# A change to a kernel

A Trainium2 kernel in Tile for eight cores. Each change is traced through the code before it is run; then its result is given, and at the end why.

## The inputs

From the reference program:

~~~python
kernel_name = 'mk_adaln_d1_jaxref_r8_b8add2'
~~~

The reference program's inputs, by name, type and shape, before any split over the cores:

~~~text
L0_attn_x: bfloat16 [8, 512, 128]
L0_attn_W_in: bfloat16 [256, 128]
L0_attn_conv_w: bfloat16 [128, 3]
L0_attn_W_x: bfloat16 [96, 128]
L0_attn_W_dt: bfloat16 [128, 64]
L0_attn_b_dt: bfloat16 [128]
L0_attn_A_log: bfloat16 [128, 16]
L0_attn_D_param: bfloat16 [128]
L0_attn_W_C: bfloat16 [128, 16]
L0_attn_W_out: bfloat16 [128, 128]
L0_ffn_gate_w: bfloat16 [2, 128]
L0_ffn_w1: bfloat16 [2, 128, 512]
L0_ffn_b1: bfloat16 [2, 512]
L0_ffn_w2: bfloat16 [2, 512, 128]
L0_ffn_b2: bfloat16 [2, 128]
L0_ffn_sw1: bfloat16 [128, 512]
L0_ffn_sb1: bfloat16 [512]
L0_ffn_sw2: bfloat16 [512, 128]
L0_ffn_sb2: bfloat16 [128]
L0_c: bfloat16 [8, 128]
L0_wmod: bfloat16 [128, 768]
~~~

## The kernel

This version passes the check below.

~~~python
from contextlib import ExitStack
from concourse import bass, mybir
F32 = mybir.dt.float32
BF16 = mybir.dt.bfloat16
AF = mybir.ActivationFunctionType
ALU = mybir.AluOpType
ET = mybir.EngineType
T, D, N, R, H = 512, 128, 16, 64, 512
Q = T // 2
HT = T // 2
LN_EPS = 1e-5
DT_EPS = 1e-5
CE = 1.0 + DT_EPS
CLAMP = 9.0e18
LEN = (128, 64, 64)
Q0 = (0, 128, 192)
TILES = ((0, 1), (2,), (3,))
FFN = [8, 9, 10, 11, 0, 1, 2, 3, 4, 5, 6, 7]
BANKS = (
    "pbp0 pv01 B02 pp10 pp12 B11 pC0 pf0_0 pf0_1 pf0_4 pf0_5 pf0_8 pf1_5 pf2_1 pf2_4",
    "pdt1 pe00 pv10 B21 pf0_6 pf0_10 pf1_1 pt2 pg2 pf2_3",
    "pxc0 pdt0 pp00 B01 pv02 pe03 pe10 pe12 pfo2",
    "phT1 pxc1 puT0 pv03 B03 pe13 pC1 po0 pt0 pg0 pf0_3 pf0_7 pf0_9 pt1 pg1 pf1_3 pf2_0 pf2_5",
    "phT0 pbp1 pz0 pv00 pe01 pe02 B20 pp11 pb1 pf0_2 y2 pf1_2 po2",
    "pww pcomb pwo pwz puT1 pp01 pp03 pv13 pp13 pfo0 pf1_4",
    "pmod pwk y0 pz1 y1 pf0_11 po1 pf1_0",
    "B00 pp02 B10 pv11 pe11 pv12 pfo1 pf2_2 spin",
)
ORDER = """
spin@14 ln1_0@V c_exp@A c_silu@V rstd1_0@A ln1_1@V mod_mm@P cdiag@G xn_0@V mod@A wz_mm@P rstd1_1@A wk_mm@P
gates@V wkz@A hT_mm0@P tl0@A xn_1@V gdiag@G hEO_0@V spin@2 ww_mm@P hT_mm1@P wwT@V z_mm0@P hEO_1@V bdt@G wk@A
spin@1 comb_mm@P a_f@A dcol@G z_e0@A hn@V conv1@P adiag1@G comb@A z_mm1@P z_d0@V conv0@P sg_e1@A adiag2@G
z_e1@A wo_mm@P xs1@V sg_e0@A adiag0@G woTD@V spin@3 C_mm1@P tl1@A xs0@V bp_mm1@P dt_mm1@P gwn@G bp1@V woT@V
spin@1 dt_mm0@P dge12@G b1c_mm@P dgo12@V bp_mm0@P xsn@V dgo13@V dge11@G bp0@A dt_e0@A spin@2 C_mm0@P dgo01@V
gb@A dgo00@G dt_m0@V dt_e1@A C0@V dt_l0@A dge00@G dt_m1@V w2g21@V C1@A dt0@V dt_l1@A dgs0@G dgo02@G w2g00@V
b1c@A spin@12 pv02@P dtp0@V u0@V pv00@P w2g01@G dge02@V V02@A pp02@P dge01@V uT_mm0@P pv01@P V00@A dgs1@G
dt1@V pp00@P adiag3@G V01@A pp01@P uT0@V dtp1@V pe00@P Vu02@V Vu00@G A00@A pv03@P Vu01@V Bo02@P A02@A
dgo11@V pp11@P Bo01@P u1@V V03@A w2g10@G dgo03@V Bo00@P Bv00@P A11@A z_d1@V w2g11@G Bo03@P Vu03@V A01@A
yo0@P pe01@P S00@V dge03@G Bv01@P AE00@A pp03@P Bv02@P AE01@A dge13@G pv10@P S01@V A03@A yS00@P E00@G pe02@P
V10@A pv12@P uT_mm1@P AE02@A Bv03@P S02@V E01@G pe03@P uT1@A yE00@P AE03@A yS01@P pp13@P S03@V V12@A pp10@P
E02@G yE01@P A13@A yS02@P pv11@P A10@A Vu12@V pv13@P dge10@G E03@V yE02@P V11@A yS03@P Vu10@V I10@G V13@A
yE03@P Vu11@V b2g@G pe11@P ty0@V I11@G pp12@P AE11@A dgo10@G L2o0@P cz0@V w2g20@V po0@P A12@A yo1@P inj10@G
pe10@P x1m0@V gwb@G Bo10@P AE10@A x1a0@V Bv10@P Bo11@P I12@G bn0@V Vu13@G Bv11@P Bi10@P pe12@P S10@V pe13@P
rs0@A Bo12@P AE12@A I13@G Bv12@P Bo13@P inj11@G AE13@A Bv13@P xn20@V inj20@G Bi11@P yS10@P E10@G S11@V
Bi20@P pt0@P L2o1@P L2o2@P h20@A yE10@P S20@V inj21@G L10_0@P yS11@P E11@G R0_0@A pg0@P Bi21@P L10_1@P m00@V
L20_0@P L10_2@P R0_1@A E20@G S21@V yE11@P R0_2@A L10_7@P L20_1@P cz1@A L10_5@P R0_7@A L20_2@P yo2@P yS20@P
R0_5@A m10@G ty1@V L10_6@P E21@V po1@P L10_4@P R0_6@A L10_3@P x1m1@V yE20@P R0_4@A x1a1@V yS21@P R0_3@A
yE21@P bn1@V L10_8@P L10_11@P ty2@V L10_9@P rs1@A L10_10@P R0_8@V po2@P L20_3@P R0_9@A L20_4@P xn21@V
L20_5@P L20_6@P R0_10@A x1m2@V L20_7@P pt1@P L20_8@P R0_11@A x1a2@G L20_9@P h21@V L20_10@P L20_11@P bn2@V
pg1@P L11_0@P m01@V L11_1@P rs2@A res0@V L11_3@P m11@V R1_1@A L11_2@P bc0@G xn22@V L11_4@P R1_0@V R1_2@A
pt2@P L11_5@P R1_3@V R1_4@A L21_0@P L21_1@P h22@A R1_5@V L21_2@P L21_3@P L21_4@P pg2@P L21_5@P L12_1@P m02@V
L12_0@P res1@V m12@G R2_1@A L12_3@P R2_0@A L12_2@P bc1@G R2_3@V L12_4@P R2_2@A L12_5@P R2_4@A L22_0@P
L22_1@P R2_5@A L22_2@P L22_3@P L22_4@P L22_5@P res2@V bc2@G
""".split()
def input_shard_spec():
    cores = ("core_a", "core_b", "hbm")
    return {"L0_attn_x": (cores, None, None), "L0_c": (cores, None)}
def kernel(tc, ins, outs):
    nc = tc.nc
    out = outs[0]
    g = {k.replace("L0_", ""): v[tuple(slice(None) for _ in v.shape)] for k, v in ins.items()}
    units = {}
    def u(name, fn, eng, dur):
        units[name, eng] = fn
    with (
        ExitStack() as st_,
        tc.sbuf_pool(name="const", bufs=1) as cp,
        tc.psum_pool(name="ps", bufs=1) as pp_,
        tc.manual_schedule(engines={ET.PE, ET.Activation, ET.DVE, ET.Pool}),
    ):
        def ct(shape, dt=F32, name=None):
            return cp.tile(shape, dt, name=name)
        every = [ct([128 if ln == 128 else 64, 8, 2, D], BF16, f"every{ci}") for ci, ln in enumerate(LEN)]
        cc = st_.enter_context(
            tc.collective(replica_groups=[list(range(8))], shared_outs=[e[:] for e in every], sems=3))
        store = [pp_.tile([128, 512], F32, name=f"bank{k}") for k in range(8)]
        bank_of = {name: k for k, names in enumerate(BANKS) for name in names.split()}
        def P(name, dt=F32):
            ap = store[bank_of[name]][:]
            return ap if dt == F32 else ap.bitcast(dt)
        ww = ct([D, 2, 96], BF16, "ww")
        nc.gpsimd.memset(ww[:], 0.0)
        brow = ct([128, 3, H], BF16, "brow")
        b2 = ct([128, D], BF16, "b2")
        nc.scalar.preload_act_table_set("natural_log_exp_and_others")
        ones = ct([128, 256], BF16, "ones")
        nc.vector.memset(ones[:], 1.0)
        nc.vector.memset(brow[:], 0.0)
        nc.vector.memset(b2[:], 0.0)
        ident = ct([128, 128], BF16, "ident")
        def diag(o, src, nn):
            nc.gpsimd.affine_select(
                out=o, in_=src.unsqueeze(2).to_broadcast([128, nn, 128]), compare_op=ALU.is_equal,
                fill=0.0, base=0, pattern=[[0, nn], [-1, 128]], channel_multiplier=1,
            )
        nc.gpsimd.affine_select(
            out=ident[:], in_=ones[:, 0:128], compare_op=ALU.is_equal, fill=0.0, base=0,
            pattern=[[-1, 128]], channel_multiplier=1,
        )
        kc = ct([128, 3], F32, "kc")
        for i, v in enumerate((LN_EPS, 1.0, CE)):
            nc.vector.memset(kc[:, i : i + 1], v)
        hEO = ct([128, 2, Q + 2], BF16, "hEO")
        nc.vector.memset(hEO[:, 1, 0:1], 0.0)
        nc.vector.memset(hEO[:, 0, Q + 1 : Q + 2], 0.0)
        sel = ct([96, 17], BF16, "sel")
        nc.gpsimd.memset(sel[:, 16:17], 0.0)
        nc.gpsimd.memset(sel[64:80, 16:17], 1.0)
        nc.gpsimd.tensor_copy(sel[:, 0:16], ident[0:96, 64:80])
        A0 = ct([128, N, 128], F32, "A0")
        A1 = ct([128, 2, N, 64], F32, "A1")
        nc.gpsimd.memset(A0[:, :, 0:1], 0.0)
        cz = [ct([128, ln + 1], BF16, f"cz{ci}") for ci, ln in enumerate(LEN)]
        for t_ in cz:
            nc.gpsimd.memset(t_[:], 0.0)
        dtb = ct([128, 2, Q + 1], BF16, "dtb")
        nc.gpsimd.memset(dtb[:, :, Q : Q + 1], 0.0)
        load = nc.sync.dma_start
        x_sb = ct([128, 4, D], BF16, "x_sb")
        xin = g["attn_x"][0]
        load(out=x_sb[:, 0:2], in_=xin[0:HT].rearrange("(p j) d -> p j d", j=2))
        c_bf = ct([128, 1], BF16, "c_bf")
        load(out=c_bf[:], in_=g["c"].rearrange("a d -> d a"))
        load(out=x_sb[:, 2:4], in_=xin[HT:].rearrange("(i p) d -> p i d", p=128))
        wmod = ct([128, 6, D], BF16, "wmod")
        load(out=wmod[:], in_=g["wmod"].rearrange("c (k d) -> c k d", k=6))
        conv_w = ct([128, 3], BF16, "conv_w")
        load(out=conv_w[:], in_=g["attn_conv_w"])
        w_in = ct([128, 2, D], BF16, "w_in")
        load(out=w_in[:], in_=g["attn_W_in"].rearrange("(a e) d -> e a d", a=2))
        load(out=ww[:, 0, 0:R], in_=g["attn_W_dt"])
        w_x = ct([96, D], BF16, "w_x")
        load(out=w_x[:], in_=g["attn_W_x"])
        load(out=ww[:, 1, 80:96], in_=g["attn_W_C"])
        a_log = ct([D, N], BF16, "a_log")
        load(out=a_log[:], in_=g["attn_A_log"])
        colb = ct([128, 2], BF16, "colb")
        load(out=colb[:, 0:1], in_=g["attn_b_dt"].rearrange("(d a) -> d a", a=1))
        load(out=colb[:, 1:2], in_=g["attn_D_param"].rearrange("(d a) -> d a", a=1))
        w_out = ct([D, D], BF16, "w_out")
        load(out=w_out[:], in_=g["attn_W_out"])
        gw = ct([128, 2], BF16, "gw")
        load(out=gw[:], in_=g["ffn_gate_w"].rearrange("e d -> d e"))
        w1 = ct([D, 3, H], BF16, "w1")
        load(out=w1[:, 2, :], in_=g["ffn_sw1"])
        load(out=w1[:, 0:2, :], in_=g["ffn_w1"].rearrange("e d h -> d e h"))
        load(out=brow[0:1, 0:2], in_=g["ffn_b1"].rearrange("(a e) h -> a e h", a=1))
        load(out=brow[0:1, 2], in_=g["ffn_sb1"].rearrange("(a h) -> a h", a=1))
        w2 = ct([128, 12, D], BF16, "w2")
        load(out=w2[:, 8:12], in_=g["ffn_sw2"].rearrange("(c p) d -> p c d", p=128))
        load(out=w2[:, 0:8], in_=g["ffn_w2"].rearrange("e (c p) d -> p (e c) d", p=128))
        load(out=b2[0:2, :], in_=g["ffn_b2"])
        load(out=b2[2:3, :], in_=g["ffn_sb2"].rearrange("(a d) -> a d", a=1))
        def spin(n):
            for _ in range(n):
                nc.tensor.matmul(P("spin")[:, 0:256], ones[:, 0:128], ones[:, 0:256], start=True, stop=True)
        def mat(o, a, b, start=True, stop=True):
            nc.tensor.matmul(o, a, b, start=start, stop=stop)
        ec = ct([128, 1], F32, "ec")
        sc = ct([128, 1], BF16, "sc")
        mod = ct([128, 6], F32, "mod")
        c1 = ct([128, 2], F32, "c1")
        u("c_exp", lambda: nc.scalar.activation(ec[:], c_bf[:], AF.Exp, scale=-1.0), "A", 0.094)
        def f():
            nc.vector.tensor_scalar_add(ec[:], ec[:], 1.0)
            nc.vector.reciprocal(ec[:], ec[:])
            nc.vector.tensor_mul(sc[:], ec[:], c_bf[:])
        u("c_silu", f, "V", 0.45)
        st1 = ct([128, 4, 6], F32, "st1")
        mv1 = ct([128, 4, 2], F32, "mv1")
        rs1 = ct([128, 4], F32, "rs1")
        xn = ct([128, 4, D], BF16, "xn")
        for h in range(2):
            def f(h=h):
                for i in (2 * h, 2 * h + 1):
                    nc.vector.bn_stats(st1[:, i, :], x_sb[:, i, :])
                for i in (2 * h, 2 * h + 1):
                    nc.vector.bn_aggr(mv1[:, i, :], st1[:, i, :])
            u(f"ln1_{h}", f, "V", 0.6)
            def f(h=h):
                r = rs1[:, 2 * h : 2 * h + 2]
                nc.scalar.activation(r, mv1[:, 2 * h : 2 * h + 2, 1], AF.Ln, bias=kc[:, 0:1])
                nc.scalar.activation(r, r, AF.Exp, scale=-0.5)
            u(f"rstd1_{h}", f, "A", 0.43)
            def f(h=h):
                for i in (2 * h, 2 * h + 1):
                    nc.vector.tensor_scalar(
                        xn[:, i, :], x_sb[:, i, :], mv1[:, i, 0:1], rs1[:, i : i + 1], ALU.subtract, ALU.mult)
            u(f"xn_{h}", f, "V", 0.446)
        def f():
            for k in range(6):
                mat(P("pmod")[:, k : k + 1], wmod[:, k, :], sc[:])
        u("mod_mm", f, "P", 0.16)
        def f():
            nc.scalar.copy(mod[:], P("pmod")[:, 0:6])
            nc.scalar.activation(c1[:], P("pmod")[:, 1:6:3], AF.Identity, bias=kc[:, 1:2])
        u("mod", f, "A", 0.2)
        cdiag = ct([128, 3, 128], BF16, "cdiag")
        wk = ct([128, 4, 128], BF16, "wk")
        u("cdiag", lambda: diag(cdiag[:], conv_w[:], 3), "G", 0.465)
        def f():
            for k in range(3):
                mat(P("pwk")[:, k * 128 : (k + 1) * 128], w_in[:, 0, :], cdiag[:, k, :])
        u("wk_mm", f, "P", 0.33)
        u("wk", lambda: nc.scalar.activation(
            wk[:, 0:3].rearrange("p a b -> p (a b)"), P("pwk")[:, 0:384], AF.Copy, scale=0.5), "A", 0.371)
        u("wk", lambda: nc.vector.tensor_scalar_mul(wk[:, 0:3].rearrange("p a b -> p (a b)"), P("pwk")[:, 0:384], 0.5), "V", 0.465)
        u("tl0", lambda: nc.scalar.preload_act_table_set("exp_and_others"), "A", 1.283)
        u("tl1", lambda: nc.scalar.preload_act_table_set("natural_log_exp_and_others"), "A", 1.283)
        for h in range(2):
            def f(h=h):
                for i in range(2):
                    nc.tensor.transpose(P(f"phT{h}", BF16)[:, i * 128 : (i + 1) * 128], xn[:, 2 * h + i, :], ident[:])
            u(f"hT_mm{h}", f, "P", 0.21)
            pat = ("d (i p) -> d i p", "d (p i) -> d i p")[h]
            dst = hEO[:, :, 1 + 128 * h : 129 + 128 * h]
            u(f"hEO_{h}", lambda h=h, pat=pat, dst=dst: nc.vector.tensor_scalar(
                dst, P(f"phT{h}", BF16)[:, 0:HT].rearrange(pat, i=2), c1[:, 0:1], mod[:, 0:1], ALU.mult, ALU.add), "V", (0.319, 0.4)[h])
            u(f"hEO_{h}", lambda h=h, pat=pat, dst=dst: nc.scalar.activation(
                dst, P(f"phT{h}", BF16)[:, 0:HT].rearrange(pat, i=2), AF.Identity, scale=c1[:, 0:1], bias=mod[:, 0:1]), "A", 0.451)
        for h in range(2):
            def f(h=h):
                q0 = 128 * h
                taps = (((1, 0), (0, 1), (1, 1)), ((0, 1), (1, 1), (0, 2)))
                for i in range(2):
                    for k in range(3):
                        src, o = taps[i][k]
                        mat(P(f"pxc{h}")[:, i * 128 : (i + 1) * 128], wk[:, k, :], hEO[:, src, q0 + o : q0 + o + 128],
                            start=(k == 0), stop=(k == 2))
            u(f"conv{h}", f, "P", 0.34)
        wwT = ct([96, 256], BF16, "wwT")
        comb = ct([128, 273], BF16, "comb")
        def f():
            mat(P("pww")[0:96, 0:128], ww[:, 0, :], ident[:])
            mat(P("pww")[0:96, 128:256], ww[:, 1, :], ident[:])
        u("ww_mm", f, "P", 0.21)
        u("wwT", lambda: nc.vector.tensor_copy(wwT[:], P("pww")[0:96, 0:256]), "V", 0.331)
        u("wwT", lambda: nc.scalar.copy(wwT[:], P("pww")[0:96, 0:256]), "A", 0.264)
        def f():
            mat(P("pcomb")[:, 0:256], w_x[:], wwT[:])
            mat(P("pcomb")[:, 256:273], w_x[:], sel[:])
        u("comb_mm", f, "P", 0.22)
        u("comb", lambda: nc.vector.tensor_copy(comb[:], P("pcomb")[:, 0:273]), "V", 0.349)
        u("comb", lambda: nc.scalar.copy(comb[:], P("pcomb")[:, 0:273]), "A", 0.28)
        bdt2 = ct([128, 2], F32, "bdt2")
        dcol = ct([128, 1], F32, "dcol")
        def f():
            nc.gpsimd.tensor_copy(bdt2[:, 0:1], colb[:, 0:1])
            nc.gpsimd.tensor_scalar_add(bdt2[:, 1:2], colb[:, 0:1], DT_EPS)
        u("bdt", f, "G", 0.3)
        a_f = ct([128, N], F32, "a_f")
        adiag = ct([128, N, 128], BF16, "adiag")
        u("a_f", lambda: nc.scalar.activation(a_f[:], a_log[:], AF.Exp), "A", 0.107)
        for k in range(4):
            u(f"adiag{k}", lambda k=k: diag(adiag[:, 4 * k : 4 * k + 4], a_f[:, 4 * k : 4 * k + 4], 4), "G", 0.579)
        xs = ct([128, 2, Q], BF16, "xs")
        uu = ct([128, 2, Q], BF16, "uu")
        dtp = ct([128, Q], BF16, "dtp")
        sg = ct([128, 2, Q], F32, "sg")
        lt = ct([128, 2, Q], F32, "lt")
        uT = ct([128, 4, D], BF16, "uT")
        bp = ct([128, 4, 17], BF16, "bp")
        Csb = ct([128, 2, Q], BF16, "Csb")
        sz = ct([128, 4, D], F32, "sz")
        szf = sz[:].rearrange("p a b -> p (a b)")
        QS = [slice(0, 128), slice(128, 256)]
        def v3(ps):
            return ps[:, 0:HT].rearrange("d (i p) -> d i p", i=2)
        dgs = [ct([128, 128], BF16, f"dgs{h}") for h in range(2)]
        dgo = [[ct([128, 4, 128], BF16, f"dgo{h}{k}") for k in range(4)] for h in range(2)]
        dge = [[ct([128, 4, 128], BF16, f"dge{h}{k}") for k in range(4)] for h in range(2)]
        V = [[ct([128, 4, 128], BF16, f"V{h}{k}") for k in range(4)] for h in range(2)]
        AE = [ct([128, N, 128], BF16, f"AE{h}") for h in range(2)]
        inj = ct([128, N, 2], F32, "inj")
        injs = ct([128, 2, N], BF16, "injs")
        S = [ct([128, N, ln], BF16, f"S{ci}") for ci, ln in enumerate(LEN)]
        E = [ct([128, N, ln], BF16, f"E{ci}") for ci, ln in enumerate(LEN)]
        def half(h):
            qs = QS[h]
            s_, l_ = sg[:, :, qs], lt[:, :, qs]
            u(f"sg_e{h}", lambda: nc.scalar.activation(s_, v3(P(f"pxc{h}")), AF.Tanh), "A", 0.264)
            u(f"xs{h}", lambda: nc.vector.scalar_tensor_tensor(
                xs[:, :, qs], s_, 1.0, v3(P(f"pxc{h}")), ALU.add, ALU.mult), "V", 0.335)
            u(f"dt_mm{h}", lambda: mat(P(f"pdt{h}")[:, 0:HT], comb[:, 0:128], xs[:, :, qs]), "P", 0.131)
            def f():
                for i in range(2):
                    mat(P(f"pbp{h}")[:, i * 17 : (i + 1) * 17], xs[:, i, qs], comb[:, 256:273])
            u(f"bp_mm{h}", f, "P", 0.05)
            u(f"bp{h}", lambda: nc.vector.tensor_copy(
                bp[:, 2 * h : 2 * h + 2, :].rearrange("p a b -> p (a b)"), P(f"pbp{h}")[:, 0:34]), "V", 0.1)
            u(f"bp{h}", lambda: nc.scalar.copy(
                bp[:, 2 * h : 2 * h + 2, :].rearrange("p a b -> p (a b)"), P(f"pbp{h}")[:, 0:34]), "A", 0.08)
            u(f"dt_e{h}", lambda: nc.scalar.activation(l_, v3(P(f"pdt{h}")), AF.Exp, bias=bdt2[:, 0:1]), "A", 0.358)
            u(f"dt_m{h}", lambda: nc.vector.tensor_scalar_min(l_, l_, CLAMP), "V", 0.202)
            u(f"dt_m{h}", lambda: nc.gpsimd.tensor_scalar_min(l_, l_, CLAMP), "G", 0.81)
            u(f"dt_l{h}", lambda: nc.scalar.activation(l_, l_, AF.Ln, scale=CE, bias=kc[:, 2:3]), "A", 0.4)
            u(f"dt{h}", lambda: nc.vector.scalar_tensor_tensor(
                dtb[:, :, qs], v3(P(f"pdt{h}")), bdt2[:, 1:2], l_, ALU.add, ALU.max), "V", 0.396)
            u(f"u{h}", lambda: nc.vector.tensor_mul(uu[:, :, qs], dtb[:, :, qs], xs[:, :, qs]), "V", 0.202)
            u(f"dtp{h}", lambda: nc.vector.tensor_add(dtp[:, qs], dtb[:, 0, qs], dtb[:, 1, qs]), "V", 0.135)
            def f():
                for i in range(2):
                    nc.tensor.transpose(P(f"puT{h}", BF16)[:, i * 128 : (i + 1) * 128], uu[:, i, qs], ident[:])
            u(f"uT_mm{h}", f, "P", 0.135)
            u(f"uT{h}", lambda: nc.vector.tensor_copy(
                uT[:, 2 * h : 2 * h + 2, :].rearrange("p a b -> p (a b)"), P(f"puT{h}", BF16)[:, 0:HT]), "V", 0.198)
            u(f"uT{h}", lambda: nc.scalar.copy(
                uT[:, 2 * h : 2 * h + 2, :].rearrange("p a b -> p (a b)"), P(f"puT{h}", BF16)[:, 0:HT]), "A", 0.264)
            u(f"dgs{h}", lambda: diag(dgs[h][:].unsqueeze(1), bp[:, 2 * h, 16:17], 1), "G", 0.238)
        def prep(h, k):
            n0, q0 = 4 * k, 128 * h
            ns = slice(n0, n0 + 4)
            t = f"{h}{k}"
            for nm, dst, i in (("dgo", dgo, 1), ("dge", dge, 0)):
                u(f"{nm}{t}", lambda dst=dst, i=i: diag(dst[h][k][:], bp[:, 2 * h + i, ns], 4), "G", 0.579)
                u(f"{nm}{t}", lambda dst=dst, i=i: nc.vector.tensor_tensor(
                    dst[h][k][:], ident[:].unsqueeze(1).to_broadcast([128, 4, 128]),
                    bp[:, 2 * h + i, ns].unsqueeze(2).to_broadcast([128, 4, 128]), ALU.mult), "V", 0.335)
            u(f"pv{t}", lambda: mat(P(f"pv{t}")[:], dtb[:, 1, q0 : q0 + 128], adiag[:, ns, :]), "P", 0.263)
            u(f"V{t}", lambda: nc.scalar.activation(
                V[h][k][:].rearrange("p a b -> p (a b)"), P(f"pv{t}")[:], AF.Exp, scale=-1.0), "A", 0.478)
            for e, d_ in (("V", 0.335), ("G", 1.107)):
                u(f"Vu{t}", lambda e=e: (nc.vector if e == "V" else nc.gpsimd).tensor_tensor(
                    V[h][k][:], V[h][k][:], uT[:, 2 * h : 2 * h + 1, :].to_broadcast([128, 4, 128]), ALU.mult), e, d_)
            def f():
                for j in range(4):
                    mat(P(f"pp{t}")[:, j * 128 : (j + 1) * 128], adiag[:, n0 + j, :], dtp[:, q0 : q0 + 128])
            u(f"pp{t}", f, "P", 0.264)
            def f():
                p3 = P(f"pp{t}")[:].rearrange("d (n p) -> d n p", n=4)
                if h == 0:
                    nc.scalar.activation(A0[:, ns, 1:128], p3[:, :, 1:128], AF.Exp, scale=-1.0)
                else:
                    nc.scalar.activation(
                        A1[:, :, ns, :].rearrange("d c n q -> d n c q"), p3.rearrange("d n (c q) -> d n c q", c=2),
                        AF.Exp, scale=-1.0)
            u(f"A{t}", f, "A", (0.474, 0.478)[h])
            if h:
                def f():
                    nc.gpsimd.tensor_copy(inj[:, ns, :], A1[:, :, ns, 0].rearrange("d c n -> d n c"))
                    nc.gpsimd.memset(A1[:, :, ns, 0:1], 0.0)
                u(f"I{t}", f, "G", 0.25)
            def f():
                for j in range(4):
                    mat(P(f"pe{t}")[:, j * 128 : (j + 1) * 128], adiag[:, n0 + j, :], dtb[:, 0, q0 + 1 : q0 + 129])
            u(f"pe{t}", f, "P", 0.264)
            u(f"AE{t}", lambda: nc.scalar.activation(
                AE[h][:, ns, :].rearrange("d n p -> d (n p)"), P(f"pe{t}")[:], AF.Exp, scale=-1.0), "A", 0.478)
            def f():
                if h == 0:
                    mat(P(f"B0{k}")[:], uT[:, 1, :], dgo[h][k][:], start=True, stop=False)
                else:
                    for c in range(2):
                        mat(P(f"B{1 + c}{k // 2}")[:, (k % 2) * 256 : (k % 2) * 256 + 256], uT[:, 3, :],
                            dgo[h][k][:, :, 64 * c : 64 * c + 64], start=(k % 2 == 0), stop=False)
            u(f"Bo{t}", f, "P", 0.263)
            def f():
                if h == 0:
                    for j in range(4):
                        mat(P(f"B0{k}")[:, j * 128 : (j + 1) * 128], V[h][k][:, j, :], dge[h][k][:, j, :], start=False, stop=(j == 3))
                else:
                    for c in range(2):
                        for j in range(4):
                            o = (k % 2) * 256 + j * 64
                            mat(P(f"B{1 + c}{k // 2}")[:, o : o + 64], V[h][k][:, j, :],
                                dge[h][k][:, j, 64 * c : 64 * c + 64], start=False, stop=False)
            u(f"Bv{t}", f, "P", 0.264)
        def yv(ci):
            return P(f"y{ci}")[:, 0:320].rearrange("d (i p) -> d i p", i=2)
        def scan(ci):
            ln = LEN[ci]
            ng = 512 // ln
            h, off = (0, 0) if ci == 0 else (1, 64 * (ci - 1))
            def f():
                mat(yv(ci)[:, 0, 0 : ln + 1], ident[:], cz[ci][:], start=True, stop=False)
                mat(yv(ci)[:, 0, 0:ln], uT[:, 2 * h, :], dgs[h][:, off : off + ln], start=False, stop=False)
            u(f"yo{ci}", f, "P", 0.135)
            for k in range(N // ng):
                ns = slice(k * ng, k * ng + ng)
                t = f"{ci}{k}"
                if ci:
                    u(f"inj{t}", lambda ns=ns: nc.gpsimd.tensor_tensor(
                        injs[:, ci - 1, ns], inj[:, ns, ci - 1], S[ci - 1][:, ns, LEN[ci - 1] - 1], ALU.mult), "G", 0.166)
                    def f(k=k, t=t):
                        for j in range(2):
                            mat(P(f"B{t}")[:].rearrange("d (n p) -> d n p", n=8)[:, 4 * j : 4 * j + 4, 0], ident[:],
                                injs[:, ci - 1, 8 * k + 4 * j : 8 * k + 4 * j + 4], start=False, stop=(j == 1))
                    u(f"Bi{t}", f, "P", 0.05)
                a = A0[:, ns, :] if ci == 0 else A1[:, ci - 1, ns, :]
                ae = AE[0][:, ns, :] if ci == 0 else AE[1][:, ns, off : off + 64]
                u(f"S{t}", lambda ns=ns, a=a, t=t: nc.vector.tensor_tensor_scan(
                    S[ci][:, ns, :].rearrange("d n t -> d (n t)"), a.rearrange("d n t -> d (n t)"), P(f"B{t}")[:],
                    0.0, ALU.mult, ALU.add), "V", 1.116)
                for e, d_ in (("V", 0.335), ("G", 1.107)):
                    u(f"E{t}", lambda ns=ns, ae=ae, e=e: (nc.vector if e == "V" else nc.gpsimd).tensor_tensor(
                        E[ci][:, ns, :], ae, S[ci][:, ns, :], ALU.mult), e, d_)
                def f(k=k):
                    for n in range(k * ng, k * ng + ng):
                        mat(yv(ci)[:, 1, 0:ln], ident[:], S[ci][:, n, :], start=False, stop=False)
                u(f"yS{t}", f, "P", 0.264)
                def f(k=k):
                    for n in range(k * ng, k * ng + ng):
                        mat(yv(ci)[:, 0, 1 : ln + 1], ident[:], E[ci][:, n, :], start=False, stop=(n == N - 1))
                u(f"yE{t}", f, "P", 0.264)
            if ci < 2:
                u(f"cz{ci}", lambda: nc.scalar.copy(cz[ci + 1][:, 0:1], yv(ci)[:, 0, ln : ln + 1]), "A", 0.052)
                u(f"cz{ci}", lambda: nc.vector.tensor_copy(cz[ci + 1][:, 0:1], yv(ci)[:, 0, ln : ln + 1]), "V", 0.066)
        xsn = ct([128, Q], BF16, "xsn")
        hn = ct([128, Q], BF16, "hn")
        gab = ct([128, 2], F32, "gab")
        gdiag = ct([128, 2, 128], BF16, "gdiag")
        woT = ct([128, 128], BF16, "woT")
        woTD = ct([128, 128], BF16, "woTD")
        gb = ct([128, 128], BF16, "gb")
        gwb = ct([128, 2, 128], BF16, "gwb")
        w2g = ct([128, 12, D], BF16, "w2g")
        b2g = ct([128, D], BF16, "b2g")
        b1c = ct([128, 12], F32, "b1c")
        def prep_z(h):
            zh = szf[:, h * HT : (h + 1) * HT]
            def f():
                for i in range(2):
                    lh = hEO[:, i, 1:129] if h == 0 else hn[:, i * 128 : (i + 1) * 128]
                    mat(P(f"pz{h}")[:, i * 128 : (i + 1) * 128], lh, wk[:, 3, :])
            u(f"z_mm{h}", f, "P", 0.135)
            u(f"z_e{h}", lambda: nc.scalar.activation(zh, P(f"pz{h}")[:, 0:HT], AF.Tanh), "A", 0.264)
            u(f"z_d{h}", lambda: nc.vector.scalar_tensor_tensor(
                zh, zh, 1.0, P(f"pz{h}")[:, 0:HT], ALU.add, ALU.mult), "V", 0.335)
        def prep_C(h):
            u(f"C_mm{h}", lambda: mat(P(f"pC{h}")[:, 0:HT], comb[:, 128:256], xs[:, :, QS[h]]), "P", 0.131)
            u(f"C{h}", lambda: nc.scalar.copy(Csb[:, :, QS[h]], v3(P(f"pC{h}"))), "A", 0.264)
            u(f"C{h}", lambda: nc.vector.tensor_copy(Csb[:, :, QS[h]], v3(P(f"pC{h}"))), "V", 0.335)
        def prep_tail():
            gp = ct([128, 2], F32, "gp")
            gm = ct([128, 2], F32, "gm")
            def f():
                graw = mod[:, 2::3]
                nc.vector.tensor_scalar(gm[:], graw, 0.0, 0.5, ALU.is_ge, ALU.subtract)
                nc.vector.scalar_tensor_tensor(gp[:], graw, -1.0, graw, ALU.mult, ALU.max)
                nc.vector.tensor_scalar(gp[:], gp[:], 0.25, 2.0, ALU.max, ALU.mult)
                nc.vector.tensor_mul(gab[:], gp[:], gm[:])
            u("gates", f, "V", 0.45)
            def f():
                graw = mod[:, 2::3]
                nc.gpsimd.tensor_scalar(gm[:], graw, 0.0, 0.5, ALU.is_ge, ALU.subtract)
                nc.gpsimd.tensor_scalar_mul(gp[:], graw, -1.0)
                nc.gpsimd.tensor_tensor(gp[:], gp[:], graw, ALU.max)
                nc.gpsimd.tensor_scalar(gp[:], gp[:], 0.25, 2.0, ALU.max, ALU.mult)
                nc.gpsimd.tensor_mul(gab[:], gp[:], gm[:])
            u("gates", f, "G", 1.1)
            u("gdiag", lambda: diag(gdiag[:], gab[:], 2), "G", 0.37)
            def f():
                mat(P("pwo")[:, 0:128], w_out[:], gdiag[:, 0, :])
                mat(P("pwo")[:, 128:256], ones[:, 0:128], gdiag[:, 1, :])
            u("wo_mm", f, "P", 0.132)
            u("wz_mm", lambda: mat(P("pwz")[:, 0:128], w_in[:, 1, :], ident[:]), "P", 0.07)
            u("dcol", lambda: nc.gpsimd.tensor_copy(dcol[:], colb[:, 1:2]), "G", 0.124)
            for e, cp_, d_ in (("A", nc.scalar.copy, 0.158), ("V", nc.vector.tensor_copy, 0.198)):
                u("woT", lambda cp_=cp_: cp_(woT[:], P("pwo")[:, 0:128]), e, d_)
                u("gb", lambda cp_=cp_: cp_(gb[:], P("pwo")[:, 128:256]), e, d_)
            u("wkz", lambda: nc.scalar.activation(wk[:, 3], P("pwz")[:, 0:128], AF.Copy, scale=0.5), "A", 0.158)
            u("wkz", lambda: nc.vector.tensor_scalar_mul(wk[:, 3], P("pwz")[:, 0:128], 0.5), "V", 0.198)
            u("woTD", lambda: nc.vector.tensor_scalar_mul(woTD[:], P("pwo")[:, 0:128], dcol[:]), "V", 0.258)
            u("hn", lambda: nc.gpsimd.tensor_copy(hn[:].rearrange("d (p i) -> d i p", i=2), hEO[:, :, 129:257]), "G", 0.379)
            u("hn", lambda: nc.vector.tensor_copy(hn[:].rearrange("d (p i) -> d i p", i=2), hEO[:, :, 129:257]), "V", 0.2)
            u("hn", lambda: nc.scalar.copy(hn[:].rearrange("d (p i) -> d i p", i=2), hEO[:, :, 129:257]), "A", 0.27)
        def prep_tail2():
            u("xsn", lambda: nc.gpsimd.tensor_copy(xsn[:].rearrange("d (p i) -> d i p", i=2), xs[:, :, 128:256]), "G", 0.379)
            u("xsn", lambda: nc.vector.tensor_copy(xsn[:].rearrange("d (p i) -> d i p", i=2), xs[:, :, 128:256]), "V", 0.2)
            u("xsn", lambda: nc.scalar.copy(xsn[:].rearrange("d (p i) -> d i p", i=2), xs[:, :, 128:256]), "A", 0.27)
            gwn = ct([128, 2], F32, "gwn")
            def f():
                nc.gpsimd.tensor_copy(gwn[:, 0:1], gw[:, 0:1])
                nc.gpsimd.tensor_scalar_mul(gwn[:, 1:2], gw[:, 1:2], -1.0)
            u("gwn", f, "G", 0.3)
            u("gwb", lambda: nc.gpsimd.tensor_tensor(
                gwb[:], ones[:].rearrange("p (a b) -> p a b", a=2),
                gwn[:].unsqueeze(2).to_broadcast([128, 2, 128]), ALU.mult), "G", 0.65)
            def f():
                for i in range(2):
                    nc.vector.tensor_scalar_mul(gwb[:, i], ones[:, 0:128], gwn[:, i : i + 1])
            u("gwb", f, "V", 0.3)
            def f():
                for k in range(12):
                    e, c = divmod(FFN[k], 4)
                    mat(P("pb1")[:, k : k + 1], brow[:, e, c * 128 : (c + 1) * 128], ones[:, 0:1], start=(k == 0), stop=(k == 11))
            u("b1c_mm", f, "P", 0.35)
            u("b1c", lambda: nc.scalar.copy(b1c[:], P("pb1")[:, 0:12]), "A", 0.06)
            u("b1c", lambda: nc.vector.tensor_copy(b1c[:], P("pb1")[:, 0:12]), "V", 0.08)
            for e in (2, 0, 1):
                for hf in range(2):
                    for eng, d_ in (("G", 0.62), ("V", 0.21)):
                        u(f"w2g{e}{hf}", lambda e=e, hf=hf, eng=eng: (nc.vector if eng == "V" else nc.gpsimd).tensor_tensor(
                            w2g[:, 4 * e + 2 * hf : 4 * e + 2 * hf + 2], w2[:, 4 * e + 2 * hf : 4 * e + 2 * hf + 2],
                            gb[:].unsqueeze(1).to_broadcast([128, 2, 128]), ALU.mult), eng, d_)
            u("b2g", lambda: nc.gpsimd.tensor_tensor(b2g[:], b2[:], gb[:], ALU.mult), "G", 0.383)
        def tail(ci):
            np_ = LEN[ci]
            ln = 2 * np_
            nt = len(TILES[ci])
            i0 = TILES[ci][0]
            q0 = Q0[ci]
            qs = slice(q0, q0 + np_)
            w = ln == 256
            ty = ct([128, ln], BF16, f"ty{ci}")
            x1 = ct([128, nt, D], F32, f"x1{ci}")
            st = ct([128, nt, 6], F32, f"st{ci}")
            mv = ct([128, nt, 2], F32, f"mv{ci}")
            rs = ct([128, nt], F32, f"rs{ci}")
            xn2 = ct([128, nt, D], BF16, f"xn2{ci}")
            h2 = ct([128, 3, ln], BF16, f"h2{ci}")
            hr = ct([128, 12 * ln], BF16, f"hr{ci}")
            res = ct([128, nt, D], BF16, f"res{ci}")
            ev = every[ci]
            ty3 = ty[:].rearrange("d (i p) -> d i p", i=2) if nt == 2 else ty[:].rearrange("d (p i) -> d i p", i=2)
            u(f"ty{ci}", lambda: nc.vector.tensor_mul(ty3, yv(ci)[:, :, 0:np_], Csb[:, :, qs]), "V", 0.335 if w else 0.202)
            def f():
                for j in range(nt):
                    o = P(f"po{ci}")[:, j * 128 : (j + 1) * 128]
                    lx = xs[:, j, qs] if nt == 2 else xsn[:, 2 * q0 - HT : 2 * q0 - HT + 128]
                    mat(o, lx, woTD[:], start=True, stop=False)
                    mat(o, ty[:, j * 128 : (j + 1) * 128], woT[:], start=False, stop=True)
            u(f"po{ci}", f, "P", 0.132 * nt)
            def pv_(n):
                return P(f"{n}{ci}")[:, 0:ln].rearrange("p (j d) -> p j d", j=nt)
            u(f"x1m{ci}", lambda: nc.vector.tensor_mul(x1[:], pv_("po"), sz[:, i0 : i0 + nt, :]), "V", 0.335 if w else 0.202)
            for e, d_ in (("V", 0.335 if w else 0.202), ("G", 0.623 if w else 0.381)):
                u(f"x1a{ci}", lambda e=e: (nc.vector if e == "V" else nc.gpsimd).tensor_tensor(
                    x1[:], x1[:], x_sb[:, i0 : i0 + nt, :], ALU.add), e, d_)
            def f():
                for j in range(nt):
                    nc.vector.bn_stats(st[:, j, :], x1[:, j, :])
                for j in range(nt):
                    nc.vector.bn_aggr(mv[:, j, :], st[:, j, :])
            u(f"bn{ci}", f, "V", 0.6 if w else 0.40)
            def f():
                nc.scalar.activation(rs[:], mv[:, :, 1], AF.Ln, bias=kc[:, 0:1])
                nc.scalar.activation(rs[:], rs[:], AF.Exp, scale=-0.5)
            u(f"rs{ci}", f, "A", 0.43)
            def f():
                for j in range(nt):
                    nc.vector.tensor_scalar(
                        xn2[:, j, :], x1[:, j, :], mv[:, j, 0:1], rs[:, j : j + 1], ALU.subtract, ALU.mult)
            u(f"xn2{ci}", f, "V", 0.256 * nt)
            def f():
                for j in range(nt):
                    nc.tensor.transpose(P(f"pt{ci}", BF16)[:, j * 128 : (j + 1) * 128], xn2[:, j, :], ident[:])
            u(f"pt{ci}", f, "P", 0.066 * nt)
            u(f"h2{ci}", lambda: nc.scalar.activation(
                h2[:, 2, :], P(f"pt{ci}", BF16)[:, 0:ln], AF.Identity, scale=c1[:, 1:2], bias=mod[:, 3:4]), "A", 0.451 if w else 0.344)
            u(f"h2{ci}", lambda: nc.vector.tensor_scalar(
                h2[:, 2, :], P(f"pt{ci}", BF16)[:, 0:ln], c1[:, 1:2], mod[:, 3:4], ALU.mult, ALU.add), "V", 0.455 if w else 0.32)
            def f():
                mat(P(f"pg{ci}")[:, 0:ln], gwb[:, 0, :], h2[:, 2, :], start=True, stop=False)
                mat(P(f"pg{ci}")[:, 0:ln], gwb[:, 1, :], h2[:, 2, :], start=False, stop=True)
            u(f"pg{ci}", f, "P", 0.131 * nt)
            u(f"m0{ci}", lambda: nc.vector.scalar_tensor_tensor(
                h2[:, 0, :], P(f"pg{ci}")[:, 0:ln], 0.0, h2[:, 2, :], ALU.is_ge, ALU.mult), "V", 0.335 if w else 0.202)
            for e, d_ in (("V", 0.202 if w else 0.135), ("G", 0.623 if w else 0.381)):
                u(f"m1{ci}", lambda e=e: (nc.vector if e == "V" else nc.gpsimd).tensor_tensor(
                    h2[:, 1, :], h2[:, 2, :], h2[:, 0, :], ALU.subtract), e, d_)
            nb = 256 // ln
            def f():
                for j in range(nt):
                    mat(P(f"pfo{ci}")[:, j * 128 : (j + 1) * 128], ones[:, 0:128], b2g[:], start=(j == 0), stop=False)
            u(f"L2o{ci}", f, "P", 0.066 * nt)
            for k0 in range(12 // nb):
                t = f"{ci}_{k0}"
                def f(k0=k0, t=t):
                    for k in range(nb):
                        e, c = divmod(FFN[k0 * nb + k], 4)
                        o = P(f"pf{t}")[:, k * ln : (k + 1) * ln]
                        if not w:
                            mat(o, brow[:, e, c * 128 : (c + 1) * 128], ones[:, 0:ln], start=True, stop=False)
                        mat(o, w1[:, e, c * 128 : (c + 1) * 128], h2[:, e, :], start=w, stop=True)
                u(f"L1{t}", f, "P", 0.132 if w else 0.264)
                o = hr[:, k0 * 256 : k0 * 256 + 256]
                b = b1c[:, k0 : k0 + 1] if w else 0.0
                u(f"R{t}", lambda o=o, t=t, b=b: nc.scalar.activation(
                    o, P(f"pf{t}")[:, 0:256], AF.Relu, bias=b), "A", 0.264 if not w else 0.358)
                u(f"R{t}", lambda o=o, t=t, b=b: nc.vector.tensor_scalar(
                    o, P(f"pf{t}")[:, 0:256], b, 0.0, ALU.add, ALU.max), "V", 0.331 if not w else 0.39)
                def f(k0=k0):
                    for k in range(k0 * nb, k0 * nb + nb):
                        for j in range(nt):
                            mat(P(f"pfo{ci}")[:, j * 128 : (j + 1) * 128], hr[:, k * ln + j * 128 : k * ln + (j + 1) * 128],
                                w2g[:, FFN[k], :], start=False, stop=(k == 11 and j == nt - 1))
                u(f"L2{t}", f, "P", 0.132)
            u(f"res{ci}", lambda: nc.vector.tensor_add(res[:], pv_("pfo"), x1[:]), "V", 0.335 if w else 0.202)
            def f():
                s = 2 * q0
                recv = cc.sems[ci]
                dst = ev[:] if w else ev[:].rearrange("p r j d -> p r (j d)")
                src, pat = (res[:], "R p j d -> S p R j d") if w else (res[:, 0], "R (p j) d -> S p R (j d)")
                inc = cc.remote_dma_broadcast_einops(dst, src, remote_sem=recv, repeat=pat, sizes=None if w else {"j": 2})
                cc.wait_inc(recv, inc, acquire=[ev[:]])
                nc.sync.dma_start(out=out[:, s : s + ln, :].rearrange("r (p j) d -> p r j d", j=2), in_=ev[:])
            u(f"bc{ci}", f, "G", 0.1)
        prep_tail()
        half(0)
        half(1)
        prep_z(0)
        for k in range(4):
            prep(0, k)
        scan(0)
        for k in range(4):
            prep(1, k)
        prep_C(0)
        prep_C(1)
        prep_z(1)
        prep_tail2()
        scan(1)
        tail(0)
        scan(2)
        tail(1)
        tail(2)
        for item in ORDER:
            name, eng = item.split("@")
            if name == "spin":
                spin(int(eng))
            else:
                units[name, eng]()
~~~

## The check

Each version is built for the chip and then run in the instruction-level simulator with its race detector on. The run must end, and the outputs must be finite and agree with the reference within bounds. A version can fail by a data race, a semaphore race, a deadlock, NaN or inf, wrong values, a read of memory that it has not written, or a refusal by the build. The simulator fills memory that was never written with NaN and refuses most reads of bytes that still belong to an earlier tile. Tile gives a tile its slot at its first write; tiles of one tag take their slots in the order in which the code first writes them, while other ready work may be reordered; a deadlock over slots is found when the kernel is built.

## Change 1, to the kernel above

~~~diff
--- before.py
+++ after.py
@@ -17,39 +17,39 @@
 TILES = ((0, 1), (2,), (3,))
 FFN = [8, 9, 10, 11, 0, 1, 2, 3, 4, 5, 6, 7]
 BANKS = (
-    "pbp0 pv01 B02 pp10 pp12 B11 pC0 pf0_0 pf0_1 pf0_4 pf0_5 pf0_8 pf1_5 pf2_1 pf2_4",
-    "pdt1 pe00 pv10 B21 pf0_6 pf0_10 pf1_1 pt2 pg2 pf2_3",
-    "pxc0 pdt0 pp00 B01 pv02 pe03 pe10 pe12 pfo2",
-    "phT1 pxc1 puT0 pv03 B03 pe13 pC1 po0 pt0 pg0 pf0_3 pf0_7 pf0_9 pt1 pg1 pf1_3 pf2_0 pf2_5",
-    "phT0 pbp1 pz0 pv00 pe01 pe02 B20 pp11 pb1 pf0_2 y2 pf1_2 po2",
-    "pww pcomb pwo pwz puT1 pp01 pp03 pv13 pp13 pfo0 pf1_4",
-    "pmod pwk y0 pz1 y1 pf0_11 po1 pf1_0",
-    "B00 pp02 B10 pv11 pe11 pv12 pfo1 pf2_2 spin",
+    "B00 pv13 pb1 y1 pf0_7 pf0_8 po1 pf1_5 pf2_1 pf2_4",
+    "pv02 B02 pe10 B10 pp12 pe13 pC1 pf0_1 y2 po2",
+    "pxc0 pdt0 pv03 pp03 pe03 pv10 pp10 B20 pg0 pf0_4 pf0_5 pt1 pg1 pf1_2",
+    "phT1 pxc1 pdt1 puT1 pv11 pp11 pe11 pe12 pt0 pf0_0 pf0_2 pf0_9 pf1_1 pt2 pg2 pf2_2",
+    "phT0 pwo pz0 pv00 B01 pv12 B11 po0 pfo1 pf2_3",
+    "pww pcomb pwz puT0 pbp1 pe00 pp01 B03 B21 pC0 pf0_3 pf0_6 pf0_10 pf0_11 pf1_0 pf1_4 pf2_0 pf2_5",
+    "pmod pwk pbp0 pp02 y0 pp13 pz1 pfo0 pf1_3",
+    "pp00 pv01 pe01 pe02 pfo2 spin",
 )
 ORDER = """
 spin@14 ln1_0@V c_exp@A c_silu@V rstd1_0@A ln1_1@V mod_mm@P cdiag@G xn_0@V mod@A wz_mm@P rstd1_1@A wk_mm@P
-gates@V wkz@A hT_mm0@P tl0@A xn_1@V gdiag@G hEO_0@V spin@2 ww_mm@P hT_mm1@P wwT@V z_mm0@P hEO_1@V bdt@G wk@A
-spin@1 comb_mm@P a_f@A dcol@G z_e0@A hn@V conv1@P adiag1@G comb@A z_mm1@P z_d0@V conv0@P sg_e1@A adiag2@G
-z_e1@A wo_mm@P xs1@V sg_e0@A adiag0@G woTD@V spin@3 C_mm1@P tl1@A xs0@V bp_mm1@P dt_mm1@P gwn@G bp1@V woT@V
-spin@1 dt_mm0@P dge12@G b1c_mm@P dgo12@V bp_mm0@P xsn@V dgo13@V dge11@G bp0@A dt_e0@A spin@2 C_mm0@P dgo01@V
-gb@A dgo00@G dt_m0@V dt_e1@A C0@V dt_l0@A dge00@G dt_m1@V w2g21@V C1@A dt0@V dt_l1@A dgs0@G dgo02@G w2g00@V
-b1c@A spin@12 pv02@P dtp0@V u0@V pv00@P w2g01@G dge02@V V02@A pp02@P dge01@V uT_mm0@P pv01@P V00@A dgs1@G
-dt1@V pp00@P adiag3@G V01@A pp01@P uT0@V dtp1@V pe00@P Vu02@V Vu00@G A00@A pv03@P Vu01@V Bo02@P A02@A
-dgo11@V pp11@P Bo01@P u1@V V03@A w2g10@G dgo03@V Bo00@P Bv00@P A11@A z_d1@V w2g11@G Bo03@P Vu03@V A01@A
-yo0@P pe01@P S00@V dge03@G Bv01@P AE00@A pp03@P Bv02@P AE01@A dge13@G pv10@P S01@V A03@A yS00@P E00@G pe02@P
-V10@A pv12@P uT_mm1@P AE02@A Bv03@P S02@V E01@G pe03@P uT1@A yE00@P AE03@A yS01@P pp13@P S03@V V12@A pp10@P
-E02@G yE01@P A13@A yS02@P pv11@P A10@A Vu12@V pv13@P dge10@G E03@V yE02@P V11@A yS03@P Vu10@V I10@G V13@A
-yE03@P Vu11@V b2g@G pe11@P ty0@V I11@G pp12@P AE11@A dgo10@G L2o0@P cz0@V w2g20@V po0@P A12@A yo1@P inj10@G
-pe10@P x1m0@V gwb@G Bo10@P AE10@A x1a0@V Bv10@P Bo11@P I12@G bn0@V Vu13@G Bv11@P Bi10@P pe12@P S10@V pe13@P
-rs0@A Bo12@P AE12@A I13@G Bv12@P Bo13@P inj11@G AE13@A Bv13@P xn20@V inj20@G Bi11@P yS10@P E10@G S11@V
-Bi20@P pt0@P L2o1@P L2o2@P h20@A yE10@P S20@V inj21@G L10_0@P yS11@P E11@G R0_0@A pg0@P Bi21@P L10_1@P m00@V
-L20_0@P L10_2@P R0_1@A E20@G S21@V yE11@P R0_2@A L10_7@P L20_1@P cz1@A L10_5@P R0_7@A L20_2@P yo2@P yS20@P
-R0_5@A m10@G ty1@V L10_6@P E21@V po1@P L10_4@P R0_6@A L10_3@P x1m1@V yE20@P R0_4@A x1a1@V yS21@P R0_3@A
-yE21@P bn1@V L10_8@P L10_11@P ty2@V L10_9@P rs1@A L10_10@P R0_8@V po2@P L20_3@P R0_9@A L20_4@P xn21@V
-L20_5@P L20_6@P R0_10@A x1m2@V L20_7@P pt1@P L20_8@P R0_11@A x1a2@G L20_9@P h21@V L20_10@P L20_11@P bn2@V
-pg1@P L11_0@P m01@V L11_1@P rs2@A res0@V L11_3@P m11@V R1_1@A L11_2@P bc0@G xn22@V L11_4@P R1_0@V R1_2@A
-pt2@P L11_5@P R1_3@V R1_4@A L21_0@P L21_1@P h22@A R1_5@V L21_2@P L21_3@P L21_4@P pg2@P L21_5@P L12_1@P m02@V
-L12_0@P res1@V m12@G R2_1@A L12_3@P R2_0@A L12_2@P bc1@G R2_3@V L12_4@P R2_2@A L12_5@P R2_4@A L22_0@P
+gates@G wkz@A hT_mm0@P xn_1@V tl0@A hEO_0@V spin@2 ww_mm@P hT_mm1@P gdiag@G wwT@V z_mm0@P hEO_1@V bdt@G wk@A
+spin@1 comb_mm@P a_f@A dcol@G z_e0@A hn@V spin@1 conv1@P adiag1@G comb@A z_d0@V z_mm1@P conv0@P sg_e1@A
+gwn@G z_e1@A wo_mm@P adiag2@G xs1@V sg_e0@A woTD@V spin@3 dt_mm1@P tl1@A adiag3@G xs0@V bp_mm1@P C_mm1@P
+xsn@V spin@1 dt_mm0@P z_d1@V adiag0@G b1c_mm@P bp1@V gwb@V bp_mm0@P C_mm0@P dgo11@G b1c@A bp0@A dgo12@V
+dt_e0@A C0@A dge12@G dt_m0@V gb@A dgo01@V woT@A dt_l0@A dge02@G w2g20@V C1@A dgs1@G dt0@V dt_e1@A dge01@G
+w2g11@V spin@15 pv03@P w2g01@V pv01@P dgo13@G w2g10@V V03@A u0@V pv02@P dtp0@V pv00@P dgo00@V dge13@G V01@A
+uT_mm0@P pp03@P uT0@V V00@A dgo10@G pp02@P dt_m1@V pp00@P Vu01@V V02@A pp01@P dge00@G Vu03@V Bo01@P dt_l1@A
+Vu00@V Bo00@P dgo02@G Bv01@P A00@A Vu02@V Bv00@P dt1@V dgs0@G A01@A Bo02@P dge11@G S00@V Bv02@P A03@A pv11@P
+dge10@G pe00@P A02@A pv10@P dgo03@G pe01@P S01@V AE00@A yo0@P pv13@P b2g@G AE01@A yS00@P dge03@G Bo03@P
+V10@A E00@V pe02@P pv12@P E01@G V11@A dtp1@V S02@V pe03@P AE02@A Bv03@P pp11@P AE03@A yE00@P u1@V yS01@P
+E02@G A11@A S03@V yE01@P pp10@P V13@A uT_mm1@P pp12@P A10@A yS02@P I11@G uT1@V yE02@P E03@V A12@A Vu11@G
+yS03@P Vu10@V yE03@P V12@A Vu13@V Bo10@P ty0@V Bv10@P I10@G Bo11@P Vu12@V cz0@A I12@G po0@P w2g21@V inj10@G
+Bv11@P w2g00@V Bi10@P x1m0@V pp13@P pe11@P S10@V A13@A x1a0@G Bo12@P Bv12@P AE11@A Bo13@P I13@G Bv13@P bn0@V
+inj11@G pe10@P inj20@G Bi11@P Bi20@P pe12@P AE10@A S11@V L2o0@P yo1@P yS10@P rs0@A E10@G pe13@P AE12@A
+L2o2@P xn20@V L2o1@P AE13@A S20@V inj21@G pt0@P yE10@P E11@G h20@A Bi21@P yS11@P L10_0@P S21@V L10_1@P pg0@P
+R0_0@A E20@G yE11@P R0_1@A L20_0@P L10_2@P cz1@V L20_1@P ty1@V R0_2@A L10_3@P m00@V yo2@P E21@G po1@P R0_3@A
+yS20@P x1m1@V L10_5@P yE20@P x1a1@V R0_5@A L10_7@P L10_6@P bn1@V m10@G yS21@P R0_7@A yE21@P R0_6@V rs1@A
+L10_4@P L20_2@P ty2@V L10_8@P R0_4@A L10_10@P xn21@V L20_3@P po2@P R0_10@A L10_9@P L20_4@P x1m2@V pt1@P
+R0_8@A L20_5@P R0_9@V L10_11@P x1a2@G L20_6@P h21@A L20_7@P R0_11@V L20_8@P L20_9@P L20_10@P bn2@V pg1@P
+L20_11@P L11_0@P m01@V rs2@A L11_1@P res0@V L11_2@P m11@V R1_0@A bc0@G xn22@V L11_3@P R1_1@A R1_2@V L11_4@P
+R1_3@A pt2@P L11_5@P R1_4@V h22@A L21_0@P L21_1@P L21_2@P R1_5@A L21_3@P L21_4@P pg2@P L21_5@P L12_1@P m02@V
+L12_0@P res1@V m12@G R2_1@V L12_2@P R2_0@A L12_3@P bc1@G R2_2@A L12_4@P R2_3@A L12_5@P R2_4@A L22_0@P
 L22_1@P R2_5@A L22_2@P L22_3@P L22_4@P L22_5@P res2@V bc2@G
 """.split()
 def input_shard_spec():
@@ -215,7 +215,7 @@
             pat = ("d (i p) -> d i p", "d (p i) -> d i p")[h]
             dst = hEO[:, :, 1 + 128 * h : 129 + 128 * h]
             u(f"hEO_{h}", lambda h=h, pat=pat, dst=dst: nc.vector.tensor_scalar(
-                dst, P(f"phT{h}", BF16)[:, 0:HT].rearrange(pat, i=2), c1[:, 0:1], mod[:, 0:1], ALU.mult, ALU.add), "V", (0.319, 0.4)[h])
+                dst, P(f"phT{h}", BF16)[:, 0:HT].rearrange(pat, i=2), c1[:, 0:1], mod[:, 0:1], ALU.mult, ALU.add), "V", (0.319, 0.45)[h])
             u(f"hEO_{h}", lambda h=h, pat=pat, dst=dst: nc.scalar.activation(
                 dst, P(f"phT{h}", BF16)[:, 0:HT].rearrange(pat, i=2), AF.Identity, scale=c1[:, 0:1], bias=mod[:, 0:1]), "A", 0.451)
         for h in range(2):
@@ -315,7 +315,7 @@
                 u(f"{nm}{t}", lambda dst=dst, i=i: diag(dst[h][k][:], bp[:, 2 * h + i, ns], 4), "G", 0.579)
                 u(f"{nm}{t}", lambda dst=dst, i=i: nc.vector.tensor_tensor(
                     dst[h][k][:], ident[:].unsqueeze(1).to_broadcast([128, 4, 128]),
-                    bp[:, 2 * h + i, ns].unsqueeze(2).to_broadcast([128, 4, 128]), ALU.mult), "V", 0.335)
+                    bp[:, 2 * h + i, ns].unsqueeze(2).to_broadcast([128, 4, 128]), ALU.mult), "V", 0.6)
             u(f"pv{t}", lambda: mat(P(f"pv{t}")[:], dtb[:, 1, q0 : q0 + 128], adiag[:, ns, :]), "P", 0.263)
             u(f"V{t}", lambda: nc.scalar.activation(
                 V[h][k][:].rearrange("p a b -> p (a b)"), P(f"pv{t}")[:], AF.Exp, scale=-1.0), "A", 0.478)
@@ -439,7 +439,7 @@
                 nc.vector.scalar_tensor_tensor(gp[:], graw, -1.0, graw, ALU.mult, ALU.max)
                 nc.vector.tensor_scalar(gp[:], gp[:], 0.25, 2.0, ALU.max, ALU.mult)
                 nc.vector.tensor_mul(gab[:], gp[:], gm[:])
-            u("gates", f, "V", 0.45)
+            u("gates", f, "V", 0.54)
             def f():
                 graw = mod[:, 2::3]
                 nc.gpsimd.tensor_scalar(gm[:], graw, 0.0, 0.5, ALU.is_ge, ALU.subtract)
~~~

### Trace

**Step 1, the diff hunk by hunk.**
- `BANKS`: PSUM names are reassigned among the eight `store` banks; sizes are unchanged.
- `ORDER`: issue order is rewritten, and some units change engine (among them `gates@G`, `gwb@V`, `woT@A`, `C0@A`, `cz1@V`, `x1a0@G`, all `w2g*@V`).
- `hEO_`, `dgo/dge`, `gates` durations: these change the fourth argument of `u`, which does only `units[name, eng] = fn`. The durations reach no instruction.

The live questions are therefore three. Does every producer precede its consumer? Does a bank name get overwritten before its last reader? Are the newly chosen variants legal?

**Step 2, bank 0.** `b1c_mm` then `b1c`. Next `Bo00 Bv00 S00`, then `pv13` to `V13`. `yo1 yS10 yE10 yS11 yE11 cz1 ty1` comes next, and `po1` stands after `ty1`. `x1m1` then precedes `L10_7`, `R0_7` precedes `L10_8`, `R0_8` precedes `L11_5`, `R1_5` precedes `L12_1`, and `R2_1` precedes `L12_4`. All lifetimes are disjoint.

**Step 3, bank 1.** `C_mm1`..`C1`, `pv02`..`V02`, `Bo02 Bv02`..`S02`, then `pp12`..`A12`. Does `Bo10` land on unread `pp12`? `A12@A` is in the row ending `Vu11@G`, and `Bo10` is in the following row. B10 then lives through `Bo11 Bv11 Bi10 S10`; `pe10` comes after `S10`, and `AE10` precedes `pe13`. `AE13`, `L10_1`, `R0_1`, `yo2`..`ty2`, `po2`, `x1m2` follow. Disjoint.

**Step 4, bank 2.** `conv0`, `sg_e0`, `xs0`, then `dt_mm0`, whose last reader `dt0@V` comes before `pv03`. `V03` precedes `pp03`, `A03` precedes `pv10`, `V10` precedes `pe03`, `AE03` precedes `pp10`, and `A10` precedes `Bo10`, which also opens B20. Is B20 disturbed before `S20`? The units between are `po0` (bank 4), `pp13` (6), `pe11` and `pe12` (3), `pe10` and `pe13` (1), `yo1` (0) and the `L2o*` units (6, 7, 4): none is bank 2. `pg0` follows `S20`; `m00` precedes `L10_5`; then `R0_5`, `L10_4`, `R0_4`, `pt1`, `h21`, `pg1`, `m01`, `L11_2`. It holds.

**Step 5, bank 3.** The long one is `pdt1`: `dt_mm1` early, `dt_e1`, and `dt1` only in the row with `Bv00`. The next user, `pv11`, closes that same row, after `dt1`. Then `V11` precedes `pp11`, `A11` precedes `uT_mm1`, `uT1` precedes `pe11`, and `AE11` precedes `pe12`. `AE12`, `pt0`, `h20`, `L10_0`, `R0_0`, `L10_2`, `R0_2`, `L10_9`, `R0_9`, `L11_1`, `R1_1`, `pt2`, `h22`, `pg2`, `m02`, `L12_2` alternate correctly.

**Step 6, banks 4 and 5.** Bank 4: `z_d0` precedes `wo_mm`; `woTD`, `gb`, `woT` all precede `pv00`; `V00` precedes `Bo01`; `S01` precedes `pv12`; `V12` precedes `po0`; `x1m0` precedes `Bo12`; `S11` precedes `L2o1`; `res1` precedes `L12_3`. Bank 5: `wkz` precedes `ww_mm`, `wwT` precedes `comb_mm`, `comb` precedes `bp_mm1`, `bp1` precedes `C_mm0`, `C0` precedes `uT_mm0`, `uT0` precedes `pp01`, `A01` precedes `pe00`, `AE00` precedes `Bo03`, `S03` precedes `Bo12`, and `S21` precedes `L10_3`. `R0_3`, `L10_6`, `R0_6`, `L10_10`, `R0_10`, `L10_11`, `R0_11`, `L11_0`, `R1_0`, `L11_4`, `R1_4`, `L12_0`, `R2_0`, `L12_5` close it.

**Step 7, banks 6 and 7.** Bank 6: `mod` precedes `wk_mm`, `wk` precedes `z_mm1`, and `z_d1@V` was moved before `bp_mm0`, which is needed since `pz1` and `pbp0` share the bank. `bp0` precedes `pp02`, `A02` precedes `yo0`, `ty0` and `cz0` precede `pp13`, `A13` precedes `L2o0`, and `res0` precedes `L11_3`. Bank 7: the last `spin@15` precedes `pv01`; `V01`, `pp00`, `A00`, `pe01`, `AE01`, `pe02`, `AE02`, `L2o2` follow in turn.

**Step 8, accumulation flags.** The Trainium skill's PSUM page says a first matmul clears the written bits of the bank, and later ones overwrite where clear. `Bo10` has `start=(k % 2 == 0)` true and precedes `Bv10 Bo11 Bv11 Bi10`; `Bo12` likewise precedes `Bv12 Bo13 Bv13`. `yo0`, `yo1`, `yo2` each precede their `yS`/`yE`. The three `L2o` units open their own banks, and `L20_11`, `L21_5` and `L22_5` come last.

**Step 9, data order for the recurrences.** `pe00` reads `dtb[:, 0, 1:129]`, whose column 128 belongs to half 1. `dt1` stands a row earlier, so that read is valid. `inj10` needs `I10`, `I11`, `S00`, `S01`: all earlier. `inj11` follows `I13`; `inj20` follows `S10`; `inj21` follows `S11`. `Bi20` precedes `S20` and `Bi21` precedes `S21`. Are the A1 first columns zeroed after the copy and before use? `A10..A13` each precede `I10..I13`, and `I13` precedes `S11`. `E10` follows `AE10` and `AE11`; `E11` follows `AE12` and `AE13`.

**Step 10, the h=0 and h=1 products.** `uT0` precedes every `Vu0k`, and `uT1` precedes `Vu11@G`. Each `Bv` has its `dge` and `Vu` before it; the latest is `Bv03`, after `dge03@G` and `Vu03`. `Bo02` follows `dgo02`; `Bo03` follows `dgo03`. `cz0` precedes `yo1`, and `cz1@V` precedes `yo2`.

**Step 11, FFN.** `FFN` makes `L10_4..7` need `m00` and `L10_8..11` need `m10`; `L10_5` follows `m00`, and `L10_8` follows `m10`. `L11_2` follows `m01`, `L11_4` follows `m11`, `L12_2` follows `m02`, `L12_4` follows `m12`. All six `w2g` units occur; `w2g20` follows `gb`, and `w2g00` comes long before `L20_4`. Each `R0_k` precedes `L20_k`.

**Step 12, activation tables.** `rstd1_1` (Ln) precedes `tl0`. Between `tl0` and `tl1` only Copy, Exp and Tanh run. `dt_l0` follows `tl1`, and no Tanh follows it. The ScalarE page warns that a missing function does not fault; none is missing.

**Step 13, newly used variants.** `gates@G` uses SBUF `mod`, `gm`, `gp`, `gab` only, so no PSUM reaches GpSimd. Negation then max gives |graw|, as the old form did, and partitions stay lane-local. `x1a0@G` reads `x1` and `x_sb`, both SBUF. `gwb@V` follows `gwn@G` and scales `ones` by a [128,1] fp32 column. `woT@A` and `C0@A` are PSUM-to-SBUF copies. All are lawful.

**Step 14, queues.** Waits generated from this listing point backwards, so no cycle forms. `bc0`, `m12`, `bc1`, `bc2` keep their old Pool order; receive semaphores are untouched.

**Step 15, weighing.** No fault was found. The riskiest new access is `bp_mm0` into bank 6 beside `pz1`, closed by `z_d1@V` standing earlier in its row. A smaller doubt is builder acceptance of the GpSimd max and compare in `gates@G`. The forecast is a pass.

Verdict before the run: it passes the check (chance of passing: 92 in 100).

### Result

The version was refused by the build.

~~~text
AssertionError: tensor_tensor on nc.gpsimd: max with in0 dt.float32, in1 dt.float32 and out dt.float32 has no Pool-engine datapath: with a floating-point out the Pool engine runs only pow, or add, subtract and mult on floating-point inputs (neuron-cc: NCC_IBIR766 "the Pool engine only supports pow/add/subtract/mult for float TensorTensor", or NCC_IXCG966 / NCC_IXCG083 when in0 is a 32- or 64-bit integer); use nc.vector.tensor_tensor
~~~

## Trying a fix

The message refuses a tensor_tensor on nc.gpsimd with max and float32 inputs and output; for float operands Pool runs only pow, add, subtract and mult there. The new ORDER entry `gates@G` selects the Pool body of `gates`, whose `nc.gpsimd.tensor_tensor(gp[:], gp[:], graw, ALU.max)` reads the F32 tiles `gp` and `mod`. Before, `gates@V` left that body uncalled. Step 13 passed it as lawful; step 15 only doubted it. A repair can form |graw| on an engine that has the operation. The DVE variant already does so in the passing kernel, while a rewritten Pool body would still need Pool `is_ge` and `max` tensor_scalar forms. Only this engine choice is undone. The other tensor_tensor calls that ORDER puts on Pool use mult, add or subtract.

~~~diff
--- before.py
+++ after.py
@@ -29,5 +29,5 @@
 ORDER = """
 spin@14 ln1_0@V c_exp@A c_silu@V rstd1_0@A ln1_1@V mod_mm@P cdiag@G xn_0@V mod@A wz_mm@P rstd1_1@A wk_mm@P
-gates@G wkz@A hT_mm0@P xn_1@V tl0@A hEO_0@V spin@2 ww_mm@P hT_mm1@P gdiag@G wwT@V z_mm0@P hEO_1@V bdt@G wk@A
+gates@V wkz@A hT_mm0@P xn_1@V tl0@A hEO_0@V spin@2 ww_mm@P hT_mm1@P gdiag@G wwT@V z_mm0@P hEO_1@V bdt@G wk@A
 spin@1 comb_mm@P a_f@A dcol@G z_e0@A hn@V spin@1 conv1@P adiag1@G comb@A z_d0@V z_mm1@P conv0@P sg_e1@A
 gwn@G z_e1@A wo_mm@P adiag2@G xs1@V sg_e0@A woTD@V spin@3 dt_mm1@P tl1@A adiag3@G xs0@V bp_mm1@P C_mm1@P
~~~

With `gates@V` the refused call is never built. `mod@A` still comes before it and `gdiag@G` after it, so `gab` is written before Pool reads it, and no PSUM bank or SBUF size changes. The remaining risk is a fault in the new order that the early refusal hid. A recheck of the bank lifetimes and producers found none, so a pass is expected. Chance of passing: 93 in 100.

The patched version passed the check.

The pass confirms that running `gates` on the Vector engine removes the refused operation, and that the rest of the new order passes the check; it was not run on a chip. The patch cures the fault. It gives up only the move of `gates` to Pool. The uncalled Pool body still holds its max. Another place to mend is that body, for instance with max against constants only.

## Why change 1 failed

The deciding rule comes from the build's message: a two-tensor operation on GpSimd with a floating-point output has only pow, add, subtract and mult. What protected these lines before the change was that each variant in `prep_tail` is only a stored closure, and the loop over `ORDER` calls just the named one. The GpSimd body of `gates` had therefore been printed but never built.

On a chip. The build refuses this version, so no program exists and nothing reaches a chip.

The trace in hindsight. Step 13 went wrong. It checked memory ("no PSUM reaches GpSimd") and the algebra of "Negation then max", then declared "All are lawful" without asking whether the engine has that operation for float32 pairs. Step 15 named the right instruction, "builder acceptance of the GpSimd max and compare in `gates@G`", yet left it as a smaller doubt. The printed code showed that `gates` moved from V to G, so its body had no passing run behind it. Every other two-tensor GpSimd call in the kernel uses multiply, add or subtract; this max stood alone. The message objects to the max only, and the patched version does not build the compare on GpSimd.

Step 10 has a small slip: "the latest is `Bv03`" holds only for the h=0 products. `Bv13` is issued last, and it too follows its `dge13@G` and `Vu13@V`. Step 1 counts all the `w2g` units among those that change engine, but `w2g00`, `w2g20` and `w2g21` already ran on V; only `w2g01`, `w2g10` and `w2g11` moved. Step 4's list of the units between leaves out B20's own `Bv10`, `Bo11`, `Bv11` and `Bi20`, and also `Bi10` (bank 1), `Bo12`, `Bv12`, `Bo13` and `Bv13` (banks 4 and 5), `Bi11` (bank 4) and `yS10` (bank 0); none of the latter is in bank 2, so its conclusion stands. Step 12 was sound: between `tl0` and `tl1` ScalarE runs only `wk`, `a_f`, `z_e0`, `comb`, `sg_e1`, `z_e1` and `sg_e0`, which are Copy, Exp and Tanh. Step 15's riskiest access, `bp_mm0` after `z_d1@V`, was sound.

To carry over. When a schedule change selects another engine's variant of a unit, treat that body as new code and check every operation with its dtypes against that engine. On GpSimd, a two-tensor operation with a floating-point output is limited to pow, or to add, subtract and mult on floating-point inputs.
